# A change to a kernel

A Trainium2 kernel in raw Bass. Each change is traced through the code before it is run; then its result is given, and at the end why.

## The inputs

From the reference program:

~~~python
kernel_name = 'mk_gnn_preln_d4_gnn_r8_56a604'
~~~

The reference program's inputs, by name, type and shape:

~~~text
x: float32 [384, 512]
src: int32 [12672]
dst: int32 [12672]
edge_attr_128: float32 [12672, 128]
edge_type_2: int32 [12672]
L0_gnn_Wq: float32 [512, 512]
L0_gnn_Wk: float32 [512, 512]
L0_gnn_Wv: float32 [512, 512]
L0_gnn_bq: float32 [512]
L0_gnn_bk: float32 [512]
L0_gnn_bv: float32 [512]
L1_gnn_basis1: float32 [30, 512, 512]
L1_gnn_att1: float32 [2, 30]
L1_gnn_gate_w1: float32 [2, 512, 1]
L1_gnn_root1: float32 [512, 512]
L1_gnn_bias1: float32 [512]
L1_gnn_basis2: float32 [30, 512, 512]
L1_gnn_att2: float32 [2, 30]
L1_gnn_gate_w2: float32 [2, 512, 1]
L1_gnn_root2: float32 [512, 512]
L1_gnn_bias2: float32 [512]
L2_gnn_W1: float32 [512, 1024]
L2_gnn_att_src1: float32 [8, 128]
L2_gnn_att_dst1: float32 [8, 128]
L2_gnn_b1: float32 [1024]
L2_gnn_W2: float32 [1024, 512]
L2_gnn_att_src2: float32 [8, 64]
L2_gnn_att_dst2: float32 [8, 64]
L2_gnn_b2: float32 [512]
L3_gnn_W1: float32 [512, 640]
L3_gnn_b1: float32 [512]
L3_gnn_W2: float32 [512, 512]
L3_gnn_b2: float32 [512]
L3_gnn_W_ih: float32 [1536, 512]
L3_gnn_W_hh: float32 [1536, 512]
L3_gnn_b_ih: float32 [1536]
L3_gnn_b_hh: float32 [1536]
L3_gnn_gamma: float32 [512]
L3_gnn_beta: float32 [512]
L3_gnn_run_mean: float32 [512]
L3_gnn_run_var: float32 [512]
~~~

## The kernel

This version passes the check below. Parts that the changes do not touch are left out, as marked.

~~~python
from contextlib import ExitStack
import concourse.bass as bass
import concourse.mybir as mybir
from concourse.alu_op_type import AluOpType as ALU
ACT = mybir.ActivationFunctionType
AX_X = mybir.AxisListType.X
F32 = mybir.dt.float32
F32R = mybir.dt.float32r
BF16 = mybir.dt.bfloat16
F16 = mybir.dt.float16
I32 = mybir.dt.int32
P = 128
N = 384
NT = N // P
F = 512
FC = F // P
E = 12672
ET = E // P
ED = 128
HEADS = 8
D0 = F // HEADS
BASES = 30
REL = 2
# ... lines 24 to 28 left out
HALF = F // 2
SLOT = 2048
GR = 64
PJ = BASES // 2
PM = 3
TB = PJ // PM
PB = HALF // GR * TB
PS, DS = 4, 4
# ... lines 37 to 43 left out
LB = 9
WIN = 128
LW = 27
STEP = 105
PAD = 12
LAG = 3
EA = 6
XR, AHEAD = 6, 3
# ... lines 52 to 57 stand in the diff
    return [m for m in range(NB) if P * t - SLACK < per * (m + 1) and P * (t + 1) + SLACK > per * m]
VISITS = [(t, m) for t in range(ET) for m in blocks_of(t)]
FIRST = [min(v for v, (t, b) in enumerate(VISITS) if b == m) for m in range(NB)]
LAST = [max(v for v, (t, b) in enumerate(VISITS) if b == m) for m in range(NB)]
PLAIN = [sum(1 for u in range(v + 1) if u not in LAST) for v in range(len(VISITS))]
UPTO = [max(v for v, (u, b) in enumerate(VISITS) if u == t) + 1 for t in range(ET)]
def build(nc, a, out):
    with ExitStack() as ctx:
        def sb(name, shape, dt=F32):
            return ctx.enter_context(nc.sbuf_tensor(name, shape, dt))
        def sem(name):
            return ctx.enter_context(nc.semaphore(name))
# ... lines 70 to 76 stand in the diff
            return w_mix[l][:, (r * FC + c) * F:(r * FC + c + 1) * F]
        with nc.sbuf_tensor("node_head", [P, 7168], F32), nc.sbuf_tensor("gxr", [P, 2, NT, F], F32R) as gxr:
            gx_hi, gx_lo = gxr[:, 0], gxr[:, 1]
        node = sb("node", [P, 10752])
        roots = node[:, 0:4096].rearrange("p (l c n) -> p l c n", l=2, c=FC)
        wvm = node[:, 4096:5888].rearrange("p (c n) -> p c n", c=FC)
        wqkv = node[:, 5888:6656].rearrange("p (c n) -> p c n", c=FC)
        attT = node[:, 6656:7808].rearrange("p (t n) -> p t n", t=NT)
        qT = node[0:D0, 7808:8192]
        kT = node[0:D0, 8192:8576]
        yT = node[:, 4096:7168].rearrange("p (g n) -> p g n", g=REL * FC)
        oh = node[:, 8576:10304].bitcast(BF16)
        oh_s = oh[:, 0:SR * N].rearrange("p (k n) -> p k n", k=SR)
        oh_d = oh[:, SR * N:SR * N + VR * 2 * BW].rearrange("p (k e n) -> p k e n", k=VR, e=2)
        x = sb("x", [P, NT, F])
        h = sb("h", [P, NT, F])
        hT = sb("hT", [P, FC, N])
        att = h[:, :, 0:N]
# ... lines 95 to 100 left out
        dst_f = sb("dst_f", [P, ET])
        dstw_f = sb("dstw_f", [P, ET])
# ... lines 103 to 105 left out
        mixc = sb("mixc", [P, 2, BASES, REL])
        pairc = sb("pairc", [P, 2, PJ, REL])
# ... lines 108 to 119 left out
        hsum = sb("hsum", [P, FC])
# ... lines 121 to 124 left out
        ga_w = [mixm[:, 18432:22528].rearrange("p (c n) -> p c n", c=FC),
                mixm[:, 0:4096].rearrange("p (c n) -> p c n", c=2 * FC)]
        ga_wT = [mixm[:, 14336:18432].rearrange("p (j n) -> p j n", j=HEADS),
                 mixm[:, 4096:8192].rearrange("p (j n) -> p j n", j=FC)]
        ga_b = mixm[:, 8192:9728]
        C = [C1, C2]
        hx = [node[:, 0:NT * HEADS * (c + 1)].rearrange("p (t h n) -> p t h n", t=NT, h=HEADS) for c in C]
        o_ga = [node[:, 3096:6168].rearrange("p (t n) -> p t n", t=NT),
                node[:, 1560:3096].rearrange("p (t n) -> p t n", t=NT)]
        oT = node[:, 6168:9240].rearrange("p (c n) -> p c n", c=2 * FC)
        far = node[:, 9240:10392].rearrange("p (t n) -> p t n", t=NT)
        wa = [sb("wa0", [P, FC, 40]), sb("wa1", [P, 2 * FC, 40])]
        ga_a1 = sb("ga_a1", [P, FC, 40])
        waT = [mixm[0:40, 13696:14208], mixm[0:40, 14336:15360]]
        aT = mixm[0:40, 13696:14080]
        pick = sb("pick", [48, HEADS], F32R)
        pick2 = sb("pick2", [48, 2, HEADS])
        acols = sb("acols", [P, NT, 40])
        rfull = sb("rfull", [P, NT, 2, HEADS])
        rcols = sb("rcols", [P, NT, 2, 32], F32R)
        far_max = sb("far_max", [P, NT, HEADS])
        far_m = sb("far_m", [P, NT, HEADS])
        as02 = sb("as02", [P, NT, HEADS])
        den = sb("den", [P, 2, NT])
# ... lines 149 to 155 stand in the diff
        w1b = sb("w1b", [P, F])
        b_hh = rows[:].rearrange("p a n -> p (a n)")
        b_ih = mixm[:, 8192:9728]
        b1 = mixm[:, 9728:10240]
        agg = mixm[:, 0:1536].rearrange("p (t n) -> p t n", t=NT)
        aggT = mixm[:, 1536:3072].rearrange("p (c n) -> p c n", c=FC)
        ls_exp = mixm[:, 4096:5632].rearrange("p (t n) -> p t n", t=NT)
        mT = mixm[:, 4096:5632].rearrange("p (c n) -> p c n", c=FC)
        bn_rows = mixm[:, 5632:6656].rearrange("p (a n) -> p a n", a=2)
        gh = node[:, 0:4608].rearrange("p (t n) -> p t n", t=NT)
        got = [node[:, 4608:9216].rearrange("p (q n) -> p q n", q=LB),
               mixm[:, 18432:23040].rearrange("p (q n) -> p q n", q=LB)]
        ea = [node[:, 9216:10368].rearrange("p (m n) -> p m n", m=LB // LC),
              mixm[:, 24576:25728].rearrange("p (m n) -> p m n", m=LB // LC)]
        tmp = node[:, 4608:9216].rearrange("p (q n) -> p q n", q=LB)
        pre = [mixm[:, o:o + F] for o in (1536, 2048, 2560, 3584, 6656, 7168)]
        idx = sb("idx", [P, ET], I32)
        bn = sb("bn", [P, 5, FC])
        bn_ve = sb("bn_ve", [P, FC])
# ... lines 175 to 181 stand in the diff
            v7 = early[:, 9 * ET + N:9 * ET + N + NT * D0].rearrange("p (t n) -> p t n", t=NT)
# ... lines 183 to 189 stand in the diff
        with nc.sbuf_tensor("mats_head", [P, 2, NT, N], F32), nc.sbuf_tensor("counts", [P, 2, NT, N], F32R) as counts:
            c0T, c1T = counts[:, 0], counts[:, 1]
        m_hi = sb("m_hi", [P, 3, F], F32R)
        m_lo = sb("m_lo", [P, 3, F], F32R)
        oh_r = sb("oh_r", [P, 3, N], F32R)
        ex = [mats[:, 1 + k] for k in range(3)]
        ex += [mixm[:, 10240 + k * NT * N:10240 + (k + 1) * NT * N].rearrange("p (t n) -> p t n", t=NT)
               for k in range(XR - 3)]
        zs = mixm[:, 3072:3584]
        sq = [at.rearrange("p (e n) -> p e n", e=3) for at in (mixm[:, 7680:8064], node[:, 10368:10752])]
        oh_w = oh_r[:].rearrange("p k (e n) -> p k e n", e=3)
        nodes_dram = nc.dram_tensor("nodes_scratch", (N, F), F32, kind="Internal").ap()
# ... lines 202 to 208 stand in the diff
        out_cnt = sem("out_cnt")
        out_mm = sem("out_mm")
        out_set = sem("out_set")
        sums_ok = sem("sums_ok")
        ident_ok = sem("ident_ok")
        v_step = sem("v_step")
        s_step = sem("s_step")
# ... lines 216 to 221 left out
        hT_v = sem("hT_v")
        hT_s = sem("hT_s")
        hsum_ok = sem("hsum_ok")
# ... lines 225 to 242 left out
        o7_mm = sem("o7_mm")
        gate_mm = sem("gate_mm")
        gate_ok = sem("gate_ok")
        gx_hi_ok = sem("gx_hi_ok")
# ... lines 247 to 252 left out
        p_used = sem("p_used")
# ... lines 254 to 259 left out
        ld_gaa = sem("ld_gaa")
# ... lines 261 to 265 left out
        ld_ea = [[sem(f"ld_ea{e}_{m}") for m in range(LB // LC)] for e in range(2)]
        ld_got = [[sem(f"ld_got{e}_{m}") for m in range(LB // LC)] for e in range(2)]
# ... lines 268 to 298 left out
        bn_ok = sem("bn_ok")
# ... lines 300 to 303 left out
        gh_mm = sem("gh_mm")
# ... lines 305 to 328 left out
        bank = [ps[:, b, :] for b in range(8)]
        def bank3(b, w):
            return bank[b][:, 0:NT * w].rearrange("p (t n) -> p t n", t=NT)
        def cols(t):
            return slice(t * P, (t + 1) * P)
# ... lines 334 to 338 left out
        mean = node[:, 5888:5888 + F - D0]
# ... lines 340 to 344 left out
        GB = [2, 3, 1, 2, 3, 1, 2, 3, 1]
        NB3 = [7, 0, 1]
        HALVES = [slice(0, HALF), slice(HALF, F)]
        GK = [(2 + k) % 8 for k in range(12)]
        GI = {(t, e): 3 * t + e + 1 + (e == 2 and t == NT - 1) for t in range(NT) for e in range(3)}
        GP = [(t, c) for t in range(NT) for c in (HALVES if t == NT - 1 else [slice(0, F)])]
        block = ctx.enter_context(nc.Block())
        @block.sync
        def _(sp):
# ... lines 354 to 369 stand in the diff
            sp.dma_start(rows[:, 1:3], a["rows"][1:3].partition_broadcast(P)).then_inc(ld_l1, 16)
            for b in range(PS, 10):
                load_p(b)
            sp.dma_start(roots, a["roots"]).then_inc(ld_l1, 16)
            for b in range(10, 2 * PB):
# ... lines 375 to 386 stand in the diff
            sp.wait_ge(mix_done, 4 * BASES + 2 * LU)
            sp.dma_start(ga_wT[1], a["ga_w2T"]).then_inc(ld_gaT[1], 16)
            sp.dma_start(ga_w[1], a["ga_w2"]).then_inc(ld_ga[1], 16)
            sp.wait_ge(rg_mm, 2 * NT)
            sp.dma_start(w1a, a["w1a"]).then_inc(ld_l3, 16)
            sp.wait_ge(x2_ok, NT)
            sp.dma_start(b_hh, a["b_hh"].partition_broadcast(P)).then_inc(ld_l3, 16)
            sp.wait_ge(hx_mm, 2 * NT)
            sp.dma_start(w_hh, a["w_hh"]).then_inc(ld_l3, 16)
            sp.dma_start(w2, a["w2"]).then_inc(ld_ih, 16)
            def edges(i):
                e = i % 2
                for m in range(LB // LC):
                    if i >= 2:
                        sp.wait_ge(sum_ok, (i - 2) * LB + LC * m + LC)
                    at = i * (LB // LC) + m
# ... lines 403 to 408 left out
            sp.dma_start(b_ih, a["b_ih"].partition_broadcast(P)).then_inc(ld_b3, 16)
# ... lines 410 to 412 left out
            for i in range(1, ET // LB):
# ... lines 414 to 419 left out
        def _(pool):
# ... lines 421 to 424 left out
            for f, end in ((lo_f, 0), (hi_f, 1)):
                t = 0
                while t < ET:
                    edge = min(blocks_of(t)) if end == 0 else max(blocks_of(t)) + 1
                    u = t
                    while u < ET and edge == (min(blocks_of(u)) if end == 0 else max(blocks_of(u)) + 1):
# ... lines 431 to 433 left out
            for w in range(0, ET, LW):
                nc.gpsimd.memset(start_f[:, w:min(w + LW, ET)], float(STEP * (w // LW) - PAD))
            nc.gpsimd.iota(pidx[:], [[0, 1]], base=0, channel_multiplier=1,
                           allow_small_or_imprecise_dtypes=True).then_inc(consts, 1)
            def load_d(k):
                if k >= DS:
                    pool.wait_ge(mix_done, 4 * (k - DS) + 4)
                pool.dma_start(ring_d[:, k % DS, :], a["basis_d"][k]).then_inc(ld_d[k % DS], 16)
            def spread_out(l):
                for j in range(PJ):
# ... lines 444 to 446 left out
                    if j % PM == PM - 1:
# ... lines 448 to 452 left out
            pool.dma_start(rows[:, 0], a["rows"][0].partition_broadcast(P)).then_inc(ld_row0, 16)
            pool.wait_ge(ld_l0, 32)
            for k in range(DS):
                load_d(k)
            spread_out(1)
            for k in range(DS, 2 * DB):
                load_d(k)
            for n in range(2 * HEADS):
                pool.wait_ge(exg_ok, n + 1)
                hd = n % HEADS
                nc.gpsimd.tensor_tensor(ex[hd % XR], ex[hd % XR], cnt, ALU.mult).then_inc(pg_ok, 1)
            pool.wait_ge(pn_st, 16)
# ... lines 465 to 470 stand in the diff
                        out=got[e][:, q, :], out_offset=None, in_=nodes_dram,
# ... lines 472 to 480 stand in the diff
            def ln_act(s, before=None):
                act.wait_ge(ln_var, s + 1)
                nc.scalar.activation(lnv[:], ve[:], ACT.Ln).then_inc(s_step, 1)
                act.wait_ge(s_step, (s if before is None else before) + 1)
                nc.scalar.activation(y0[:], lnv[:], ACT.Exp, scale=-0.5).then_inc(ln_y, 1)
                act.wait_ge(ln_scale, s + 1)
                for t in (0, 2):
                    nc.scalar.activation(h[:, t, :], x[:, t, :], ACT.Relu, bias=nbias[:, t:t + 1],
                                         scale=rstd[:, t:t + 1]).then_inc(h_ok, 1)
            def hT_act(s):
                for c in (1, 3):
                    act.wait_ge(hT_mm, FC * s + c + 1)
                    nc.scalar.copy(hT[:, c, :], bank[HB[s][c]][:, 0:N]).then_inc(hT_s, 1)
            def rows_out(n):
                act.wait_ge(p_used, TB * (n + 1))
                l, q = divmod(n, HALF // 64)
# ... lines 497 to 614 left out
            for e in range(2):
                act.wait_ge(bnr_mm, e + 1)
                nc.scalar.copy(bn_rows[:, e, :], bank[(7, 0)[e]]).then_inc(bn_ok, 1)
# ... lines 618 to 626 left out
            def window_out(w):
                act.wait_ge(scat, min((w + 1) * LW, ET))
# ... lines 629 to 648 left out
            def upper_all():
                for q in range(LB):
                    upper(0, 0, q, True)
                with act.Fori(0, ET // LB // 2) as j:
                    for e in (1, 0):
                        for q in range(LB):
                            upper(j * (2 * LB) + (2 - e) * LB, e, q, False)
            def upper_windows():
# ... lines 657 to 660 left out
                for t in range(ET):
                    if t and t % 3 == 0 and 2 <= t // 3 + 1 < ET // 3:
# ... lines 663 to 665 left out
                    upper(t - t % LB, t // LB % 2, t % LB, t < LB)
                    if t + 6 < ET:
                        square(t + 6)
                window_out((ET - 1) // LW)
# ... lines 670 to 698 left out
        def _(dve):
# ... lines 700 to 704 left out
            def ln_vec(s, fill=(), ready=None):
                for t in range(NT):
                    if ready is not None:
# ... lines 708 to 728 left out
            def hT_vec(s):
                for c in (0, 2):
                    dve.wait_ge(hT_mm, FC * s + c + 1)
                    nc.vector.tensor_copy(hT[:, c, :], bank[HB[s][c]][:, 0:N]).then_inc(hT_v, 1)
            flat = mixc[:].rearrange("p l b r -> p (l b) r")
            def mix(u, rels=range(REL)):
                layer, b = divmod(u, BASES)
                k = u // 2
                dve.wait_ge(ld_d[k % DS], 16 * (k // DS + 1))
                basis = ring_d[:, k % DS, (u % 2) * REL * F:(u % 2 + 1) * REL * F]
# ... lines 739 to 747 left out
            def mix_last():
                done = 2 * (2 * BASES - LU)
                for c in range(2):
                    for u in range(2 * BASES - LU, 2 * BASES):
                        k = u // 2
                        dve.wait_ge(ld_d[k % DS], 16 * (k // DS + 1))
                        for r in range(REL):
                            acc = w_rows(1, r, 2 + c)
                            basis = ring_d[:, k % DS, ((u % 2) * REL + c) * F:((u % 2) * REL + c + 1) * F]
# ... lines 757 to 783 left out
            link(nc.vector.memset(hsum[:], 0.0))
# ... lines 785 to 792 left out
            link(nc.vector.scalar_tensor_tensor(out=typ0[:], in0=dstw_f[:], scalar=float(WIN - 1), in1=typ0[:],
                                                op0=ALU.is_gt, op1=ALU.add))
            link(nc.vector.tensor_tensor(typ0[:], typ0[:], lo_f[:], ALU.add))
            nc.vector.reduce_sum(outside[:], typ0[:], AX_X).then_inc(out_cnt, 1)
            dve.wait_ge(ld_x, 16)
            ln_vec(0)
            dve.wait_ge(out_mm, 1)
# ... lines 800 to 809 stand in the diff
                nc.vector.tensor_scalar(oh_d[:, k], keys[:, :, BW * m:BW * (m + 1)], v_f[:, at], None,
                                        ALU.is_equal).then_inc(oh_ok, 1)
            def visited(v):
                if v in LAST:
                    dve.wait_ge(blk_mm, LAST.index(v) + 1)
# ... lines 815 to 820 stand in the diff
                            dve.wait_ge(oh_used, m * ET + q - EB + 1)
                        make_s(q, slice(q, q + 1))
                        make_d(q, m, slice(q, q + 1))
                    with dve.Fori(1, ET // EB) as i:
                        for q in range(EB):
                            dve.wait_ge(oh_used, i * EB + (m * ET + q - EB + 1))
                            make_s(q, bass.ds(i * EB + q, 1))
                            make_d(q, m, bass.ds(i * EB + q, 1))
                dve.wait_ge(ld_mixc, 16)
# ... lines 830 to 835 stand in the diff
                            visited(UPTO[t - SR] - 1)
                        make_s(t % SR, slice(t, t + 1))
                    if v >= VR:
                        visited(v - VR)
                    make_d(v % VR, m, slice(t, t + 1))
                    if v + 1 == UPTO[t] and t in HALF_AT:
                        half = HALF_AT.index(t)
                        if half == 0:
                            dve.wait_ge(ld_mixc, 16)
# ... lines 845 to 862 left out
            for t in range(NT):
# ... lines 864 to 867 left out
                link(nc.vector.reduce_max(smax[:, t:t + 1], att[:, t, :], AX_X))
# ... lines 869 to 877 left out
            dve.wait_ge(o7_mm, 1)
# ... lines 879 to 885 left out
            hT_vec(1)
# ... lines 887 to 902 left out
            hT_vec(2)
# ... lines 904 to 909 left out
            gated(1, 1)
            for u in range(46, 2 * BASES - LU):
                mix(u)
            mix_last()
            dve.wait_ge(yT_mm, 2 * REL * FC)
            for t in range(NT):
                nc.vector.tensor_tensor(cnt[:, t, cols(t)], cnt[:, t, cols(t)], ident[:], ALU.add)
# ... lines 917 to 922 stand in the diff
                dve.wait_ge(rg_mm, NT + t + 1)
                nc.vector.tensor_tensor(x[:, t, :], x[:, t, :], bank[OB[t]], ALU.add).then_inc(x2_ok, 1)
                dve.wait_ge(x2_ok, t + 1)
            ln_vec(2, ready=add_second)
            hT_vec(3)
            dve.wait_ge(ld_gaa, 48)
            nc.vector.tensor_scalar(bn_ve[:], bn[:, 3, :], BN_EPS, None, ALU.add).then_inc(bn_var, 1)
# ... lines 930 to 1013 left out
            nc.vector.tensor_tensor(bn_s[:, 1, :], bn[:, 1, :], bn_y1[:], ALU.subtract).then_inc(bn_ok, 1)
# ... lines 1015 to 1018 left out
            hT_vec(4)
            link(nc.vector.reduce_max(smax[:], o_ga[1], AX_X))
# ... lines 1021 to 1031 left out
            def lower(base, e, q):
                dve.wait_ge(hi_ok, base + (q + 1))
                nc.vector.scalar_tensor_tensor(out=m_lo[:, q % 3, :], in0=got[e if q >= 0 else 1 - e][:, q % LB, :],
                                               scalar=0.0, in1=m_hi[:, q % 3, :].bitcast(F32), op0=ALU.max,
                                               op1=ALU.subtract).then_inc(lo_ok, 1)
            def messages(base, n, e, first, width):
                for q in range(LB):
# ... lines 1039 to 1046 left out
                                                ALU.is_equal)
                    if q >= first:
                        lower(base, e, q - 1)
            def nodes(early):
                dve.wait_ge(ld_l3, 80)
                for t in range(NT):
                    dve.wait_ge(pn_mm, t + 1)
                    nc.vector.tensor_tensor(agg[:, t, :], bank[NB3[t]], b1, ALU.add).then_inc(pn_ok, 1)
# ... lines 1055 to 1082 stand in the diff
                            edge_sum(0, 16, 0, q)
                    if n == NT * 3 - 1:
                        for q in range(early):
                            lower(0, 0, q)
                    dve.wait_ge(gh_mm, n + 1)
                    nc.vector.tensor_tensor(gh[:, t, gate_ * F:(gate_ + 1) * F], bank[GB[n]],
                                            b_hh[:, gate_ * F:(gate_ + 1) * F], ALU.add).then_inc(gh_ok, 1)
            at_branch = steps[0]
            with dve.If(strays > 0):
                nodes(0)
                messages(0, 16, 0, 1, N)
                with dve.Fori(0, ET // LB // 2) as j:
                    for e in (1, 0):
                        messages(j * (2 * LB) + (2 - e) * LB, j * 16 + 16 * (2 - e), e, 0, N)
            steps[0] = at_branch
            with dve.Else():
                nodes(2)
                for i in range(ET // LB):
                    messages(i * LB, i // 2 * 16 + 16, i % 2, 3 if i == 0 else 0, WIN)
            lower(ET - LB, 0, LB - 1)
# ... lines 1103 to 1156 left out
        def _(pe):
            def chain(o, pairs, first=True, last=True):
                for n, (l, r) in enumerate(pairs):
                    ins = nc.tensor.matmul(o, l, r, start=first and n == 0, stop=last and n == len(pairs) - 1)
                return ins
            def transpose_h(s, ready):
                for t in range(NT):
                    ready(t)
                    for c in range(FC):
                        ins = nc.tensor.transpose(bank[HB[s][c]][:, cols(t)], h[:, t, cols(c)], ident[:])
# ... lines 1167 to 1176 left out
            def attention_vectors(count):
                for g, half, j, b in folds[:count]:
                    if j == 0:
                        pe.wait_ge(ld_gaT[g], 16)
                        pe.wait_ge(ld_gaa, 48)
                    ins = nc.tensor.matmul(bank[b][0:40, :], ga_a[g][:, j, :], ga_wT[g][:, j, half * F:(half + 1) * F],
# ... lines 1183 to 1185 left out
                del folds[:count]
            def fold(g, b):
                pe.wait_ge(av_ok, 2 * g + 1)
                for c in range(FC * (g + 1)):
                    ins = nc.tensor.transpose(bank[b][:, 40 * c:40 * (c + 1)], waT[g][:, cols(c)], ident[0:40, 0:40])
                ins.then_inc(wa_mm, 1)
            def mix_rows(b):
                n = b // TB
                if b % PB < TB:
# ... lines 1195 to 1205 stand in the diff
                pe.wait_ge(hT_s, 2 * (l + 2))
                pe.wait_ge(ld_l1, 48)
                for t in range(NT):
                    ins = chain(bank3(4, REL)[:, t, :], [(hT[:, c, cols(t)], gw[:, l, c, :]) for c in range(FC)])
                ins.then_inc(gate_mm, 1)
                def from_root(t):
                    chain(bank[OB[t]], [(hT[:, c, cols(t)], roots[:, l, c, :]) for c in range(FC)], last=False)
# ... lines 1213 to 1215 left out
                for r in range(REL):
                    cT = (c0T, c1T)[r]
                    pe.wait_ge(gx_ok, NT * (REL * l + r + 1))
                    for c in range(FC):
# ... lines 1220 to 1222 left out
                        chain(bank[YB[g]][:, 0:N], [(gx_[:, j, cols(c)], cT[:, j, :])
# ... lines 1224 to 1227 left out
                for b in fill:
                    mix_rows(b)
                pe.wait_ge(yT_ok, REL * FC * (l + 1))
                def products(c, last=False):
                    for t in range(NT):
                        ins = chain(bank[OB[t]], [(yT[:, r * FC + c, cols(t)], w_rows(l, r, c)) for r in range(REL)],
# ... lines 1234 to 1247 left out
            mix_rows(0)
# ... lines 1249 to 1251 left out
            mix_rows(1)
            pe.wait_ge(hT_v, 2)
            pe.wait_ge(hT_s, 2)
            pe.wait_ge(ld_l0, 32)
            chain(bank[0][:, 0:N], [(wqkv[:, c, 0:2 * D0], hT[:, c, :]) for c in range(FC)]).then_inc(l0_mm, 1)
            mix_rows(2)
            def values():
                for t in range(NT):
                    ins = chain(bank3(2, D0)[:, t, :], [(hT[:, c, cols(t)], wqkv[:, c, 2 * D0:3 * D0])
                                                        for c in range(FC)])
                ins.then_inc(l0_mm, 1)
            def mean_value():
                pe.wait_ge(hsum_ok, 1)
                pe.wait_ge(ld_wvm, 16)
                chain(bank[3][:, 0:F - D0], [(hsum[:, c:c + 1].to_broadcast([P, P]), wvm[:, c, :])
# ... lines 1267 to 1272 left out
            def count(s, k, m, first, last):
                for_s, for_d = oh_s[:, s, :], oh_d[:, k].rearrange("p e n -> p (e n)")
                return nc.tensor.matmul(bank[4 + m % 2][:, 0:N], for_d, for_s, start=first, stop=last)
            with pe.If(strays > 0):
# ... lines 1277 to 1279 left out
                for m in range(NB):
                    for b in early_rows.get(m, ()):
                        mix_rows(b)
# ... lines 1283 to 1285 left out
                    with pe.Fori(0, ET // EB) as i:
                        for q in range(EB):
                            pe.wait_ge(oh_ok, i * EB + (m * ET + q + 1))
                            count(q, q, m, False, False).then_inc(oh_used, 1)
                    zeros([4 + m % 2], False).then_inc(blk_mm, 1)
            with pe.Else():
                for v, (t, m) in enumerate(VISITS):
                    if v == FIRST[m] and m >= 2:
                        pe.wait_ge(blk_cp, 2 * (m - 1))
                    pe.wait_ge(oh_ok, v + 1)
                    ins = count(t % SR, v % VR, m, v == FIRST[m], v == LAST[m])
                    ins.then_inc(blk_mm if v == LAST[m] else oh_used, 1)
                    if v + 1 == UPTO[t] and t == 1:
                        values()
                    if v + 1 == UPTO[t] and t == 8:
# ... lines 1301 to 1310 stand in the diff
                    ins = nc.tensor.transpose(bank[t][:, cols(k)], cntT[:, k, cols(t)], ident[:])
                    if k == NT - 1:
                        ins.then_inc(cnt_mm, 1)
# ... lines 1314 to 1326 stand in the diff
            ins.then_inc(o7_mm, 1)
            chain(bank[5][:, 0:N], [(ones[:], cnt[:, t, :]) for t in range(NT)]).then_inc(deg_mm, 1)
            for b in range(16, 19):
                mix_rows(b)
            transpose_h(1, normalised(1))
            mix_rows(19)
            relational(0, range(20, 31))
            mix_rows(31)
            mix_rows(32)
            transpose_h(2, lambda t: pe.wait_ge(h2_ok, t + 1))
            mix_rows(33)
            relational(1, range(34, 40))
            attention_vectors(HEADS)
            def attention(g):
                nh, kc, inT = C[g], FC * (g + 1), (oT if g else hT)
                done = g * HEADS
                pe.wait_ge(wa_ok, g + 1)
                chain(bank[4][0:40, 0:N], [(wa[g][:, c, :], inT[:, c, :]) for c in range(kc)]).then_inc(aT_mm, 1)
# ... lines 1345 to 1347 left out
                for t in range(NT):
                    ins = nc.tensor.transpose(bank3(5, 40)[:, t, :], aT[:, cols(t)], ident[0:40, 0:40])
# ... lines 1350 to 1357 left out
                def project(count):
                    for n, c in steps[:count]:
# ... lines 1360 to 1362 left out
                        ins = nc.tensor.matmul(bank[b][:, 0:w], inT[:, c, cols(t)],
# ... lines 1364 to 1367 left out
                    del steps[:count]
# ... lines 1369 to 1381 left out
                for t in range(NT):
                    ins = nc.tensor.transpose(bank[4][0:64, cols(t)],
# ... lines 1384 to 1402 left out
                for hd in range(HEADS):
# ... lines 1404 to 1416 left out
                    for j in range(NT):
                        ins = chain(o[:, j, :], [(ex[hd % XR][:, t, cols(j)], hx[g][:, t, hd, :])
                                                 for t in range(NT)])
                    ins.then_inc(pv_mm, 1)
                    if g == 1 and HEADS // 2 <= hd < HEADS // 2 + EA // 2:
                        for q in range(2 * hd - HEADS, 2 * hd - HEADS + 2):
# ... lines 1423 to 1426 left out
                            nc.tensor.matmul(bank[2 + q % 2], ea[0][:, q // LC, cols(q % LC)], w1b[:], start=True,
# ... lines 1428 to 1431 left out
            pe.wait_ge(hT_v, 2 * 4)
            pe.wait_ge(hT_s, 2 * 4)
# ... lines 1434 to 1436 left out
            for c in range(2 * FC):
                if c == 2 * FC - 1:
                    pe.wait_ge(wa_ok, 2)
                for t in range(NT):
                    ins = nc.tensor.transpose(bank[c][:, cols(t)], o_ga[0][:, t, cols(c)], ident[:])
# ... lines 1442 to 1446 left out
            pe.wait_ge(bn_ok, 1)
            for e in range(2):
                if e:
                    pe.wait_ge(pv_used, 2 * HEADS - 1)
                for c in range(FC):
                    ins = nc.tensor.matmul(bank[(7, 0)[e]][:, cols(c)], bn_s[:, e, c:c + 1].to_broadcast([P, P]),
                                           ident[:], start=True, stop=True)
                ins.then_inc(bnr_mm, 1)
            def edge_part(base, n, e, q, first):
# ... lines 1456 to 1459 left out
                nc.tensor.matmul(bank[4 + q % 3], ea[e][:, q // LC, cols(q % LC)], w1b[:], start=True, stop=True
                                 ).then_inc(pre_mm, 1)
            for q in range(EA, LB):
                edge_part(0, 16, 0, q, True)
            pe.wait_ge(bn_ok, 3)
            transpose_h(4, normalised(3))
            pe.wait_ge(hT_v, 2 * 5)
            pe.wait_ge(hT_s, 2 * 5)
            pe.wait_ge(ld_l3, 80)
# ... lines 1469 to 1480 stand in the diff
                for c in range(FC):
                    for m in (m_hi, m_lo):
                        ins = nc.tensor.matmul(bank[c][:, PAD:PAD + N], m[:, q % 3, cols(c)], oh_r[:, q % 3, :],
                                               start=False, stop=False)
                ins.then_inc(scat, 1)
            def scatter(t):
                if t and t % LW == 0:
# ... lines 1488 to 1491 left out
                for m in (m_hi, m_lo):
                    ins = nc.tensor.matmul(bank[7], oh_w[:, t // 3 % 3, t % 3, :], m[:, t % 3, :],
                                           start=m is m_hi and t % LW == 0,
                                           stop=m is m_lo and (t % LW == LW - 1 or t == ET - 1))
                ins.then_inc(scat, 1)
            def sums_all():
                for q in range(LAG, LB):
                    scatter_all(0, q - LAG)
                with pe.Fori(0, ET // LB // 2) as j:
                    for e in (1, 0):
                        for q in range(LB):
                            edge_part(j * (2 * LB) + (2 - e) * LB, j * 16 + 16 * (2 - e), e, q, False)
                            scatter_all(j * (2 * LB) + (2 - e) * LB, q - LAG)
                for q in range(LB - LAG, LB):
                    scatter_all(ET - LB, q)
            def sums_windows():
                def add_window(w):
                    pe.wait_ge(z_ok, w + 1)
                    final = w == (ET - 1) // LW
                    for c in range(FC):
                        ins = nc.tensor.matmul(bank[c][:, w * STEP:w * STEP + WIN], zs[:, cols(c)], ident[:],
# ... lines 1513 to 1517 left out
                for t in range(LAG, ET):
                    if t >= LB:
                        edge_part(t - t % LB, t // LB // 2 * 16 + 16, t // LB % 2, t % LB, False)
# ... lines 1521 to 1523 left out
                for t in range(ET - LAG, ET):
                    scatter(t)
                add_window((ET - 1) // LW)
# ... lines 1527 to 1537 left out
            for c in range(FC):
                for k in range(FC):
                    if c == 0:
                        pe.wait_ge((aggT_v, aggT_s)[k % 2], k // 2 + 1)
                    ins = nc.tensor.matmul(bank[4 + c][:, 0:N], w2[:, k, cols(c)], aggT[:, k, :], start=k == 0,
                                           stop=k == FC - 1)
                ins.then_inc(mT_mm, 1)
            def gate_sum(k, t, e, cs):
# ... lines 1546 to 1548 left out
                for c in range(FC):
                    if k == 1:
                        pe.wait_ge(mT_ok, c + 1)
                    ins = nc.tensor.matmul(bank[GK[k]][:, cs], mT[:, c, cols(t)],
# ... lines 1553 to 1560 left out
def kernel(**inputs):
# ... lines 1562 to 1564 left out
    def get(name):
        return np.asarray(inputs[name])
    def chunks(w):
        return w.reshape(-1, P, w.shape[1]).transpose(1, 0, 2)
    def by_rows(basis):
        return basis.reshape(TB, PM, 2, HALF // GR, GR, F).transpose(3, 0, 2, 4, 1, 5).reshape(PB, P, PM * F)
    def by_pairs(basis):
        return basis.reshape(DB, 2, 2, P, F).transpose(0, 3, 1, 2, 4).reshape(DB, P, SLOT)
    basis = [get("L1_gnn_basis1"), get("L1_gnn_basis2")]
    att = np.stack([get("L1_gnn_att1"), get("L1_gnn_att2")]).reshape(2, REL, PJ, 2)
    fold_in = np.zeros((P, HEADS + FC, 40), np.float32)
    for e, n in enumerate(("src", "dst")):
        one, two = get(f"L2_gnn_att_{n}1"), get(f"L2_gnn_att_{n}2")
# ... lines 1578 to 1580 left out
    lay = {
        "x": chunks(get("x")),
        "edge": np.stack([get(n).reshape(ET, P).T for n in ("src", "dst", "edge_type_2")], axis=1),
        "wqkv": chunks(np.concatenate([get(f"L0_gnn_W{n}")[:, F - D0:] for n in "qkv"], axis=1)),
        "bqk": np.concatenate([get("L0_gnn_bq")[F - D0:], get("L0_gnn_bk")[F - D0:]])[:, None],
        "wvm": chunks(get("L0_gnn_Wv")[:, :F - D0]),
        "rows": np.stack([get("L0_gnn_bv"), get("L1_gnn_bias1"), get("L1_gnn_bias2")]),
        "mixc": np.stack([get("L1_gnn_att1").T, get("L1_gnn_att2").T]),
        "gw": np.stack([get(f"L1_gnn_gate_w{l}")[:, :, 0].reshape(REL, FC, P).transpose(2, 1, 0) for l in (1, 2)], axis=1),
        "roots": np.stack([chunks(get("L1_gnn_root1")), chunks(get("L1_gnn_root2"))], axis=1),
        "pairc": np.repeat(att.transpose(3, 0, 2, 1), GR, axis=0),
        "basis_p": np.concatenate([by_rows(b[:, :HALF]) for b in basis]),
        "basis_d": np.concatenate([by_pairs(b[:, HALF:]) for b in basis]),
        "ga_w1": chunks(get("L2_gnn_W1")),
        "ga_w1T": chunks(get("L2_gnn_W1").T),
        "ga_w2": chunks(get("L2_gnn_W2")),
        "ga_w2T": chunks(get("L2_gnn_W2").T),
        "ga_a": fold_in,
        "ga_b": np.concatenate([get("L2_gnn_b1"), get("L2_gnn_b2")]),
        "edge_attr": get("edge_attr_128").T.reshape(ED, ET // LC, LC * P),
        "w1a": chunks(get("L3_gnn_W1").T[:F]),
        "w1b": get("L3_gnn_W1").T[F:],
# ... lines 1603 to 1609 stand in the diff
    }
    nc = bacc.Bacc("TRN2", target_bir_lowering=False, num_devices=1)
    arrays, aps = {}, {}
    for name, v in lay.items():
        v = np.ascontiguousarray(v)
        arrays[f"{name}_dram"] = v
        aps[name] = nc.dram_tensor(f"{name}_dram", v.shape, mybir.dt.from_np(v.dtype), kind="ExternalInput").ap()
    out = nc.dram_tensor("out_dram", (N, F), F32, kind="ExternalOutput").ap()
# ... lines 1618 to 1620 left out
~~~

## The check

Each version is built for the chip and then run in the instruction-level simulator with its race detector on. The run must end, and the outputs must be finite and agree with the reference within bounds. A version can fail by a data race, a semaphore race, a deadlock, NaN or inf, wrong values, a read of memory that it has not written, or a refusal by the build. The simulator fills memory that was never written with NaN and refuses most reads of bytes that still belong to an earlier tile.

## Change 1, to the kernel above

~~~diff
--- before.py
+++ after.py
@@ -52,6 +52,10 @@
 LC = 3
 LU = 6
 AT = 4
+FR = 18
+P_AT = [b % PS if b < FR else (b - FR + FR % PS) % (PS + 1) for b in range(2 * PB)]
+P_NTH = [P_AT[:b].count(P_AT[b]) for b in range(2 * PB)]
+P_PREV = [max([u for u in range(b) if P_AT[u] == P_AT[b]], default=None) for b in range(2 * PB)]
 HALF_AT = [34 + 8 * n for n in range(AT * REL)]
 def blocks_of(t):
     per = E // NB
@@ -70,7 +74,7 @@
         ps = ctx.enter_context(nc.psum_tensor("ps", [P, 8, 512], F32))
         mixm = sb("mixm", [P, 26624])
         ring_d = mixm[:, 0:DS * SLOT].rearrange("p (k n) -> p k n", k=DS)
-        ring_p = mixm[:, DS * SLOT:DS * SLOT + PS * PM * F].rearrange("p (k n) -> p k n", k=PS)
+        ring_p = [mixm[:, DS * SLOT + k * PM * F:DS * SLOT + (k + 1) * PM * F] for k in range(PS)]
         spread = mixm[:, 18432:18432 + 2 * PJ * REL * GR].rearrange("p (l j r n) -> p l j r n", l=2, j=PJ, r=REL)
         w_mix = [mixm[:, o:o + 4096] for o in (14336, 22528)]
         def w_rows(l, r, c):
@@ -149,7 +153,7 @@
         rec = sb("rec", [P, 2, NT])
         lsum = sb("lsum", [P, NT])
         lmax = sb("lmax", [P, NT])
-        w_hh = mixm[:, 18432:24576].rearrange("p (c n) -> p c n", c=FC)
+        w_hh = mixm[:, 18432:24576].rearrange("p (g c n) -> p g c n", g=3, c=FC)
         w1a = mixm[:, 24576:26624].rearrange("p (c n) -> p c n", c=FC)
         w_ih = mixm[:, 10240:16384].rearrange("p (c n) -> p c n", c=FC)
         w2 = mixm[:, 16384:18432].rearrange("p (c n) -> p c n", c=FC)
@@ -175,7 +179,8 @@
         bn_y0 = sb("bn_y0", [P, FC])
         bn_y1 = sb("bn_y1", [P, FC])
         bn_s = sb("bn_s", [P, 2, FC])
-        with nc.sbuf_tensor("early", [P, 1472], F32) as early:
+        with nc.sbuf_tensor("early", [P, PM * F], F32) as early:
+            ring_p.append(early[:])
             src_f, v_f, typ0, start_f, lo_f, hi_f = (early[:, ET * n:ET * (n + 1)] for n in range(6))
             edge_i = early[:, 6 * ET:9 * ET].bitcast(I32).rearrange("p (e n) -> p e n", e=3)
             keys = early[:, 9 * ET:9 * ET + N].bitcast(F16).rearrange("p (e n) -> p e n", e=2)
@@ -183,7 +188,7 @@
         aT_both = sb("aT_both", [40, N], F32R)
         aT_hi, aT_lo = aT_both[0:HEADS, :], aT_both[32:32 + HEADS, :]
         rT = sb("rT", [48, N], F32R)
-        rest = sb("rest", [P, 704])
+        rest = sb("rest", [P, 768])
         ga_a = [rest[:, 0:320].rearrange("p (j n) -> p j n", j=HEADS), ga_a1]
         with nc.sbuf_tensor("mats", [P, 4, NT, N], F32) as mats:
             cnt, cntT = mats[:, 0], mats[:, 1]
@@ -202,7 +207,7 @@
         ld_x, ld_edge, ld_l0, ld_mixc, ld_l1 = (sem(f"ld_{n}") for n in ("x", "edge", "l0", "mixc", "l1"))
         ld_wvm, ld_row0 = sem("ld_wvm"), sem("ld_row0")
         ld_sp = sem("ld_sp")
-        ld_p = [sem(f"ld_p{k}") for k in range(PS)]
+        ld_p = [sem(f"ld_p{k}") for k in range(PS + 1)]
         ld_d = [sem(f"ld_d{k}") for k in range(DS)]
         out_sem = sem("out_sem")
         consts = sem("consts")
@@ -354,16 +359,18 @@
             sp.dma_start(edge_i[:], a["edge"]).then_inc(ld_edge, 16)
             sp.dma_start(x[:], a["x"]).then_inc(ld_x, 16)
             sp.dma_start(pairc[:], a["pairc"]).then_inc(ld_sp, 16)
-            sp.dma_start(mixc[:], a["mixc"].partition_broadcast(P)).then_inc(ld_mixc, 16)
             def load_p(b):
-                if b >= PS:
-                    sp.wait_ge(p_used, b - PS + 1)
-                sp.dma_start(ring_p[:, b % PS, :], a["basis_p"][b]).then_inc(ld_p[b % PS], 16)
+                if P_PREV[b] is not None:
+                    sp.wait_ge(p_used, P_PREV[b] + 1)
+                elif b >= PS:
+                    sp.wait_ge(o7_mm, 1)
+                sp.dma_start(ring_p[P_AT[b]], a["basis_p"][b]).then_inc(ld_p[P_AT[b]], 16)
             load_p(0)
             sp.dma_start(wqkv, a["wqkv"]).then_inc(ld_l0, 16)
             sp.dma_start(bqk[:], a["bqk"]).then_inc(ld_l0, 16)
             load_p(1)
             sp.dma_start(wvm, a["wvm"]).then_inc(ld_wvm, 16)
+            sp.dma_start(mixc[:], a["mixc"].partition_broadcast(P)).then_inc(ld_mixc, 16)
             for b in range(2, PS):
                 load_p(b)
             sp.dma_start(gw[:], a["gw"]).then_inc(ld_l1, 16)
@@ -375,12 +382,12 @@
                 load_p(b)
             sp.wait_ge(rg_mm, NT)
             sp.dma_start(idx[:], a["edge"][:, 0, :]).then_inc(ld_idx, 16)
-            for g in range(2):
-                sp.dma_start(ga_a[g][:, :, :], a["ga_a"][:, HEADS * g:HEADS * g + HEADS // (g + 1)]).then_inc(ld_gaa, 16)
             sp.dma_start(ga_wT[0], a["ga_w1T"]).then_inc(ld_gaT[0], 16)
             sp.dma_start(w1b[:], a["w1b"]).then_inc(ld_l3, 16)
             sp.dma_start(bn[:], a["bn"]).then_inc(ld_gaa, 16)
             sp.wait_ge(p_used, 2 * PB)
+            for g in range(2):
+                sp.dma_start(ga_a[g][:, :, :], a["ga_a"][:, HEADS * g:HEADS * g + HEADS // (g + 1)]).then_inc(ld_gaa, 16)
             sp.dma_start(ga_w[0], a["ga_w1"]).then_inc(ld_ga[0], 16)
             sp.dma_start(ga_b, a["ga_b"].partition_broadcast(P)).then_inc(ld_gab, 16)
             sp.dma_start(b1, a["b1"].partition_broadcast(P)).then_inc(ld_l3, 16)
@@ -465,6 +472,8 @@
             def gathers(i):
                 e = i % 2
                 for q in range(LB):
+                    if i == 1 and q % FC == 0:
+                        pool.wait_ge(gh_mm, NT * (q // FC + 1))
                     if i >= 2:
                         pool.wait_ge(lo_ok, (i - 2) * LB + q + 1)
                     nc.gpsimd.indirect_dma_start(
@@ -472,9 +481,7 @@
                         in_offset=bass.IndirectOffsetOnAxis(ap=idx[:, i * LB + q:i * LB + q + 1], axis=0)
                     ).then_inc(ld_got[e][q // LC], 16)
             pool.wait_ge(ld_idx, 16)
-            gathers(0)
-            pool.wait_ge(gh_mm, NT * 3)
-            for i in range(1, ET // LB):
+            for i in range(ET // LB):
                 gathers(i)
         @block.scalar
         def _(act):
@@ -800,10 +807,11 @@
             nc.vector.tensor_copy(outside_i[:], bank[5][:, 511:512]).then_inc(out_set, 1)
             dve.wait_ge(out_set, 1)
             strays = dve.value_load(outside_i[0:1, 0:1])
-            hT_vec(0)
-            dve.wait_ge(hT_v, 2)
-            dve.wait_ge(hT_s, 2)
-            nc.vector.reduce_sum(hsum[:], hT[:], AX_X).then_inc(hsum_ok, 1)
+            def normalised_rows():
+                hT_vec(0)
+                dve.wait_ge(hT_v, 2)
+                dve.wait_ge(hT_s, 2)
+                nc.vector.reduce_sum(hsum[:], hT[:], AX_X).then_inc(hsum_ok, 1)
             def make_s(k, at):
                 nc.vector.tensor_scalar(oh_s[:, k, :], keys[:, 0, :], src_f[:, at], None, ALU.is_equal)
             def make_d(k, m, at):
@@ -815,6 +823,7 @@
                 else:
                     dve.wait_ge(oh_used, PLAIN[v])
             with dve.If(strays > 0):
+                normalised_rows()
                 for m in range(NB):
                     for q in range(EB):
                         if m:
@@ -830,6 +839,7 @@
                 for u in range(AT):
                     mix(u)
             with dve.Else():
+                normalised_rows()
                 for v, (t, m) in enumerate(VISITS):
                     if m == blocks_of(t)[0]:
                         if t >= SR:
@@ -917,6 +927,7 @@
                 ins = nc.vector.tensor_tensor(cntT[:, t, cols(t)], cntT[:, t, cols(t)], ident[:], ALU.add)
             link(ins)
             nc.vector.tensor_scalar(far, cntT, 0.5, FAR, ALU.is_lt, ALU.mult)
+            dve.wait_ge(p_used, 2 * PB)
             nc.vector.memset(aT_both[:].bitcast(F32), 0.0)
             nc.vector.memset(hx[0][:, :, :, C1], 1.0).then_inc(set_ok, 1)
             def add_second(t):
@@ -1055,28 +1066,29 @@
                 dve.wait_ge(ld_b3, 16)
                 link(nc.vector.tensor_tensor(b_hh[:, 0:2 * F], b_hh[:, 0:2 * F], b_ih[:, 0:2 * F], ALU.add))
                 for n in range(NT * 3):
-                    t, gate_ = divmod(n, 3)
-                    if n == 1:
+                    gate_, t = divmod(n, NT)
+                    if n == 3:
                         for j in range(NT):
                             ins = nc.vector.tensor_tensor(x[:, j, :], x[:, j, :], h[:, j, :], ALU.add)
                         link(ins)
-                    if n == 2:
+                    if n == 5:
                         dve.wait_ge(bn_ok, 3)
                         for j in range(NT):
                             ins = nc.vector.tensor_tensor(h[:, j, :], h[:, j, :], bn_rows[:, 0, :], ALU.mult)
                         link(ins)
-                    if n == 3:
+                    if n == 1:
                         dve.wait_ge(ls_sum, 1)
                         link(nc.vector.tensor_tensor(lsum[:], smax[:], lsum[:], ALU.add))
                         for j in range(NT):
                             ins = nc.vector.tensor_scalar(x[:, j, :], x[:, j, :], lsum[:, j:j + 1], None, ALU.subtract)
                         link(ins)
-                    if n == 4:
+                    if n == 2:
+                        dve.wait_ge(bn_ok, 3)
                         for j in range(NT):
                             ins = nc.vector.tensor_tensor(x[:, j, :], x[:, j, :], bn_rows[:, 1, :], ALU.add)
                         link(ins)
-                    if n in (5, 6):
-                        for q in range(3 * n - 15, 3 * n - 12):
+                    if n in (4, 6):
+                        for q in range(3 * (n // 2) - 6, 3 * (n // 2) - 3):
                             early_sum(q)
                     if n == 7:
                         for q in range(EA, LB):
@@ -1195,11 +1207,11 @@
                     pe.wait_ge(sp_ok, b // PB * TB + b % TB + 1)
                 if b % TB == 0 and n >= 2:
                     pe.wait_ge(w_cp, REL * (n - 1))
-                pe.wait_ge(ld_p[b % PS], 16 * (b // PS + 1))
+                pe.wait_ge(ld_p[P_AT[b]], 16 * (P_NTH[b] + 1))
                 for m in range(PM):
                     j = b % TB * PM + m
                     ins = nc.tensor.matmul(bank[6 + n % 2], spread[:, b // PB, j].rearrange("p r n -> p (r n)"),
-                                           ring_p[:, b % PS, m * F:(m + 1) * F], start=j == 0, stop=j == PJ - 1)
+                                           ring_p[P_AT[b]][:, m * F:(m + 1) * F], start=j == 0, stop=j == PJ - 1)
                 ins.then_inc(p_used, 1)
             def relational(l, fill):
                 pe.wait_ge(hT_v, 2 * (l + 2))
@@ -1301,10 +1313,10 @@
                         mean_value()
                     if v + 1 == UPTO[t] and t >= 16 and t % 8 == 0 and t < 96:
                         mix_rows(t // 8 + 1)
+            mix_rows(13)
             pe.wait_ge(qk_ok, 2)
             pe.wait_ge(mean_ok, 1)
             pe.wait_ge(v_ok, 1)
-            mix_rows(13)
             for k in range(NT):
                 pe.wait_ge(cntT_ok, k + 1)
                 for t in range(NT):
@@ -1314,13 +1326,13 @@
                 pe.wait_ge(blk_cp, (4, 10, 12)[k])
                 nc.tensor.matmul(bank[3 + k][:, 0:N], qT[:, cols(k)], kT, start=True, stop=True).then_inc(sc_mm, 1)
             mix_rows(14)
+            mix_rows(15)
             pe.wait_ge(cnt_ok, NT)
             pe.wait_ge(ex_ok, NT)
             for j in range(NT):
                 for t in range(NT):
                     ins = nc.tensor.transpose(bank[j][:, cols(t)], att[:, t, cols(j)], ident[:])
                 ins.then_inc(attT_mm, 1)
-            mix_rows(15)
             pe.wait_ge(attT_ok, NT)
             for t in range(NT):
                 ins = chain(bank3(4, D0)[:, t, :], [(attT[:, j, cols(t)], v7[:, j, :]) for j in range(NT)])
@@ -1469,12 +1481,12 @@
             for t in range(NT):
                 chain(bank[NB3[t]], [(hT[:, c, cols(t)], w1a[:, c, :]) for c in range(FC)]).then_inc(pn_mm, 1)
             for n in range(NT * 3):
-                t, gate_ = divmod(n, 3)
+                gate_, t = divmod(n, NT)
                 if n == 2:
                     pe.wait_ge(pn_ok, NT)
                 if n >= 3:
                     pe.wait_ge(gh_ok, n - 2)
-                chain(bank[GB[n]], [(hT[:, c, cols(t)], w_hh[:, c, gate_ * F:(gate_ + 1) * F])
+                chain(bank[GB[n]], [(hT[:, c, cols(t)], w_hh[:, gate_, c, :])
                                     for c in range(FC)]).then_inc(gh_mm, 1)
             def scatter_all(base, q):
                 pe.wait_ge(lo_ok, base + (q + 1))
@@ -1603,7 +1615,7 @@
         "b1": get("L3_gnn_b1"),
         "w2": chunks(get("L3_gnn_W2").T),
         "w_ih": chunks(get("L3_gnn_W_ih").T),
-        "w_hh": chunks(get("L3_gnn_W_hh").T),
+        "w_hh": chunks(get("L3_gnn_W_hh").T).reshape(P, FC, 3, F).transpose(0, 2, 1, 3),
         "b_ih": get("L3_gnn_b_ih"),
         "b_hh": get("L3_gnn_b_hh"),
         "bn": np.stack([get(f"L3_gnn_{n}").reshape(FC, P).T for n in ("gamma", "beta", "run_mean", "run_var", "b2")], axis=1),
~~~

### Trace

1. Hunks in the diff's order.
- Constants `FR`, `P_AT`, `P_NTH`, `P_PREV` are added.
- `ring_p` becomes a list of 4 slices of `mixm`.
- `w_hh` is viewed as (g c n).
- `early` grows to 1536 words and becomes ring slot 4; `rest` grows 704 to 768.
- `ld_p` gets a fifth semaphore.
- SP: the `mixc` load comes later, `load_p` waits by `P_PREV` or `o7_mm`, and the `ga_a` loads move behind `p_used` 40.
- Pool: gathers of block 1 wait in thirds on `gh_mm`.
- DVE: `hT_vec(0)` and `hsum` move into both branches, a `p_used` wait precedes the `aT_both` memset, and `nodes` is reordered gate-major.
- PE: `mix_rows` is re-indexed, 13 and 15 move up, and the gh loop is gate-major.
- Host: `w_hh` is re-laid out.

2. Slot tables. PJ=15, TB=5, PB=256//64*5=20, so b runs 0..39. For b<18 the slot is b%4, giving 16→0 and 17→1. From 18 on it is (b-16)%5: 18→2, 19→3, 20→4, 21→0, 22→1, 23→2, 39→3. `P_PREV`: 18→14, 19→15, 20→None, 21→16, 22→17, 23→18, 39→34. Is a slot overwritten before its matmuls end? `load_p(21)` waits for `p_used` 17, which row 16 gives, since PE still runs 0..39 in order. That closes for b=21 and likewise for 39 (waits 35).

3. Semaphore values. `ld_p[P_AT[b]], 16 * (P_NTH[b] + 1)`: slot 4 sees 20,25,30,35 with 16,32,48,64. Two loads of one slot are never in flight together, because the second waits for a matmul that waited for the first's full 16. This fits the Trainium skill's DMA page, which asks for one semaphore per in-flight slot.

4. Slot 4 shares bytes with `early`. Fields: six of 99 end at 594, `edge_i` at 891, `keys` at 1275, `v7` at 1467, all below 1536. `load_p(20)` waits `o7_mm` ≥ 1, incremented by the last chain that reads `v7`. `keys`, `src_f` and `v_f` are read by DVE in `make_s` and `make_d`; PE waited on every `oh_ok` before o7. `typ0`, `lo_f` and `edge_i` serve the preparation printed ahead of the branch. `dstw_f` and `dst_f`, which outlive it, are separate tensors. The printed lines show no later reader.

5. After `early` is released, `aT_both` (384), `rT` (384) and `rest` (768) are allocated: 1536 words, exactly the ring slot. Can anything write them while slot 4 is live? `aT_both` is memset after `dve.wait_ge(p_used, 2 * PB)`. `ga_a[0]` lies in `rest` and is now loaded after SP's own `p_used` 40. `rT` belongs to attention, after PE's last row and past the DVE wait. Without the 64-word growth slot 4 would have reached into `mats`; with 768 it does not.

6. Space: 256 more bytes per partition. The large printed tensors are 26624 + 10752 + 4608 (x, h, hT) + 4608 (`mats`, which `m_hi`, `m_lo` and `oh_r` reuse) + 512 + 1536; `rows` at three rows would be 1536. That is 50176 words; the small printed ones add about 1640, so about 51.8k words against 53248 at 208 KiB. Some allocations are left out, so the exact total cannot be formed; roughly 5 KiB is left for them and the growth is 0.25 KiB.

7. Can SP block on `o7_mm`? Rows 16..19 are loaded before it; their waits are 13,14,15,16. Row 19 needs `p_used` 16, i.e. `mix_rows(15)`, which runs before o7. PE up to o7 consumes only rows ≤15. SP loads nothing after b=20 that o7 needs: `roots`, `gw`, `rows`, `mixc`, `wvm` come earlier. Row 20 is first consumed in `relational(0, range(20, 31))`, after o7. No cycle.

8. `mix_rows(15)` moved ahead of the attention transposes. It is n=3, so it waits `w_cp` ≥ 4, given by `rows_out(1)` on ACT, itself waiting `p_used` 10. Row 9 is done at t=64 of the edge loop. Would ACT reach `rows_out(1)` only after something fed by `attT_mm`? The ACT order is in left-out lines. Row 10 in the edge loop already needs `rows_out(0)`; for `rows_out(1)` the printed lines neither show a cycle nor exclude one. `mix_rows(13)` needs only its load and bank 6, which its group already holds.

9. DVE waits for `p_used` 40 before the `set_ok` step. PE reaches row 39 in `relational(1, range(34, 40))`, ahead of `pe.wait_ge(yT_ok, ...)`. Rows 35..39 need `w_cp` 12 from `rows_out(5)`, i.e. rows through 29, and their loads. None of these printed waits needs `set_ok`. `attention_vectors(HEADS)` waits `ld_gaa` 48 after relational; SP has `p_used` 40 by then, and the three loads still total 48. DVE's `ld_gaa` wait comes later still.

10. `normalised_rows` stands in both branches, so `hT_v` gains 2 either way and `hsum_ok` 1. PE's `hT_v` 2 wait precedes its branch, and DVE's branch value comes from `outside_i`, ready before. It contains no `link`, so `steps` is unaffected. `mixc` is still awaited by `ld_mixc` before mixing.

11. `w_hh`: the host gives (P,4,1536) → (P,4,3,512) → (P,3,4,512), matching (g c n) with n=512. `w_hh[:, gate_, c, :]` is the old column slice. Values agree.

12. Gathers into `got[1]` at 18432+512q. Gate 0 weights occupy 18432..20480 (q 0..3), gate 1 to 22528 (q 4..7), gate 2 onward (q 8). Waits: q=0 needs `gh_mm` 3, q=4 needs 6, q=8 needs 9. With `gate_, t = divmod(n, NT)`, `gh_mm` 3 means n=0,1,2, all of gate 0. Each third is released only when its readers have finished. The Trainium skill's TensorE page has matmuls complete in program order, so the count is sound.

13. gh loop banks: `GB` is by n and `gh_ok` ≥ n-2 frees bank n-3; n=2 uses bank 1 after `pn_ok` 3. DVE uses the same divmod, so `gh[:, t, gate_]` gets the right product and bias.

14. Work inside the loop. x: n=1 subtracts `lsum`, n=2 adds `bn_rows[1]`, n=3 adds h, n=5 scales h. Before it was +h, h scaled, -lsum, +bn. x gets unscaled h in both, since scaling still follows the add. Each step ends in `link`, so reads of fresh data are held; n=2 has its own `bn_ok` 3. `early_sum`: n=4 gives 0..2, n=6 gives 3..5, then 6..8 at n=7. `ls_sum` is now awaited at n=1; ACT's producer lines are left out, and no printed line ties it to `gh_ok` 2.

15. Weighing: the riskiest new access is the slot 4 DMA over `early`, closed before by `sp.wait_ge(o7_mm, 1)` and after by the two `p_used` 40 waits. What remains is hidden ACT order for `w_cp` and `ls_sum` (a hang) and the unseen part of the space total. No fault is found in the printed lines; the forecast is a pass.

Verdict before the run: it passes the check (chance of passing: 82 in 100).

### Result

The version passed the check. It also gave the right result on a Trainium2 chip.

## Why change 1 passed

A near version failed with a data race:

~~~text
RaceCondition: Single-core race (core 0)
WRITE(gxr) without proper synchronization with prior op WRITE(node) that updates ld_p4 to 16, but this WRITE only waited on ld_p4 >= 0. The prior op is SDMA packets on HWDGE queue of SP (qSPDynamicHW) engines 0,1,2,3,4,5,6,7,8,9,10,11,12,13,14,15 (#30 on engine 0).
Prior Instruction I-99 :  SP DMACopy wait:S[o7_mm]>=1 out=[dt.float32@node_set+7168:[[10752, 128], [1, 1536]]] in=[dt.float32@basis_p_dram_set+3932160:[[1536, 128], [1, 1536]]] queue=qSPDynamicHW mode=Copy oob_is_err=True cce_op=AluOpType.bypass single_packet=False ant_dge_precooked=True  update:S[ld_p4]+=16
[cut]
~~~

From that version to this one (the hunks that bear on the fault; 2 others are left out):

~~~diff
--- before.py
+++ after.py
@@ -54,5 +54,5 @@
 AT = 4
 FR = 18
-P_AT = [b % PS if b < FR else (b - FR + FR % PS) % (PS + 2) for b in range(2 * PB)]
+P_AT = [b % PS if b < FR else (b - FR + FR % PS) % (PS + 1) for b in range(2 * PB)]
 P_NTH = [P_AT[:b].count(P_AT[b]) for b in range(2 * PB)]
 P_PREV = [max([u for u in range(b) if P_AT[u] == P_AT[b]], default=None) for b in range(2 * PB)]
@@ -86,5 +86,4 @@
         wvm = node[:, 4096:5888].rearrange("p (c n) -> p c n", c=FC)
         wqkv = node[:, 5888:6656].rearrange("p (c n) -> p c n", c=FC)
-        ring_p += [node[:, o:o + PM * F] for o in (7168, 8704)]
         attT = node[:, 6656:7808].rearrange("p (t n) -> p t n", t=NT)
         qT = node[0:D0, 7808:8192]
@@ -181,5 +180,6 @@
         bn_y1 = sb("bn_y1", [P, FC])
         bn_s = sb("bn_s", [P, 2, FC])
-        with nc.sbuf_tensor("early", [P, 1472], F32) as early:
+        with nc.sbuf_tensor("early", [P, PM * F], F32) as early:
+            ring_p.append(early[:])
             src_f, v_f, typ0, start_f, lo_f, hi_f = (early[:, ET * n:ET * (n + 1)] for n in range(6))
             edge_i = early[:, 6 * ET:9 * ET].bitcast(I32).rearrange("p (e n) -> p e n", e=3)
@@ -189,5 +189,5 @@
         aT_hi, aT_lo = aT_both[0:HEADS, :], aT_both[32:32 + HEADS, :]
         rT = sb("rT", [48, N], F32R)
-        rest = sb("rest", [P, 704])
+        rest = sb("rest", [P, 768])
         ga_a = [rest[:, 0:320].rearrange("p (j n) -> p j n", j=HEADS), ga_a1]
         with nc.sbuf_tensor("mats", [P, 4, NT, N], F32) as mats:
@@ -208,5 +208,5 @@
         ld_wvm, ld_row0 = sem("ld_wvm"), sem("ld_row0")
         ld_sp = sem("ld_sp")
-        ld_p = [sem(f"ld_p{k}") for k in range(PS + 2)]
+        ld_p = [sem(f"ld_p{k}") for k in range(PS + 1)]
         ld_d = [sem(f"ld_d{k}") for k in range(DS)]
         out_sem = sem("out_sem")
@@ -383,10 +383,10 @@
             sp.wait_ge(rg_mm, NT)
             sp.dma_start(idx[:], a["edge"][:, 0, :]).then_inc(ld_idx, 16)
-            for g in range(2):
-                sp.dma_start(ga_a[g][:, :, :], a["ga_a"][:, HEADS * g:HEADS * g + HEADS // (g + 1)]).then_inc(ld_gaa, 16)
             sp.dma_start(ga_wT[0], a["ga_w1T"]).then_inc(ld_gaT[0], 16)
             sp.dma_start(w1b[:], a["w1b"]).then_inc(ld_l3, 16)
             sp.dma_start(bn[:], a["bn"]).then_inc(ld_gaa, 16)
             sp.wait_ge(p_used, 2 * PB)
+            for g in range(2):
+                sp.dma_start(ga_a[g][:, :, :], a["ga_a"][:, HEADS * g:HEADS * g + HEADS // (g + 1)]).then_inc(ld_gaa, 16)
             sp.dma_start(ga_w[0], a["ga_w1"]).then_inc(ld_ga[0], 16)
             sp.dma_start(ga_b, a["ga_b"].partition_broadcast(P)).then_inc(ld_gab, 16)
@@ -928,4 +928,5 @@
             link(ins)
             nc.vector.tensor_scalar(far, cntT, 0.5, FAR, ALU.is_lt, ALU.mult)
+            dve.wait_ge(p_used, 2 * PB)
             nc.vector.memset(aT_both[:].bitcast(F32), 0.0)
             nc.vector.memset(hx[0][:, :, :, C1], 1.0).then_inc(set_ok, 1)
~~~

The riskiest change is the fifth basis slot, because its bytes have earlier and later tenants.

The near version placed slots 4 and 5 in `node` at words 7168 and 8704. `gxr` follows the 7168-word `node_head` and holds 2·3·512 = 3072 words, so it spans 7168 to 10240 and covers all of slot 4. The message names DMA I-99, source offset 3932160 = 20·128·1536, which is row 20. It waited only for `o7_mm` ≥ 1. A write of `gxr` followed with `ld_p4` ≥ 0, so nothing ordered the two. The `gxr` writer's instruction is cut; it is likely the gated-feature write of the relational layer.

Here `ring_p.append(early[:])` uses bytes that `gxr` does not cover. Earlier tenants: `v7`, the last one read, is finished when `sp.wait_ge(o7_mm, 1)` passes. Later tenants: `aT_both`, `rT` and `rest` take 384 + 384 + 768 = 1536 words, exactly the slot. `dve.wait_ge(p_used, 2 * PB)` holds the `aT_both` memset, and SP's `p_used` wait now precedes the `ga_a` loads. Growing `rest` to 768 keeps `mats` outside the slot.

The deciding rule, that unordered writes to shared bytes race, comes from the message; the overlap comes from the code. The near version's chip behaviour is not run.

The trace in hindsight. The forecast was right. Steps 4 and 5 decided it: they bound slot 4 on both sides, by `o7_mm` before and the two `p_used` 40 waits after, and count its later tenants to 1536 words. They close the kind of hazard that the near version shows, though `gxr` itself is not mentioned. Steps 5 (the writer of `rT`), 6 (the full space total), 8 (ACT's order around `rows_out(1)`) and 14 (the producer of `ls_sum`) rested on left-out lines. The result settles these for this version: the build found space, and no hang or race appeared in the run.

To carry over. When a DMA ring gains a slot in borrowed memory, list every name that covers those bytes, aliases and later allocations included, and find the wait that orders the slot's first load after the old readers and each later write after the slot's last read.
